# Layer-1 group-norm statistics moved from VectorE bn_stats over y to ScalarE accumulator outputs, with a rewritten normalisation()

A Trainium2 kernel in raw Bass, reviewed for correctness before it was run.

## The reference

~~~python
import numpy as np
import jax
import jax.numpy as jnp
def _softmax(x, axis=-1):
    return jax.nn.softmax(x, axis=axis)
def _gelu(x):
    return jax.nn.gelu(x, approximate=True)
def _silu(x):
    return jax.nn.silu(x)
def _sigmoid(x):
    return jax.nn.sigmoid(x)
def _layernorm(x, axis=-1, eps=1e-5):
    m = jnp.mean(x, axis=axis, keepdims=True)
    v = jnp.var(x, axis=axis, keepdims=True)
    return (x - m) / jnp.sqrt(v + eps)
def _scatter_add(tgt, idx, src, axis=0):
    return tgt.at[idx].add(src)
def _segment_sum(src, seg, n):
    return jax.ops.segment_sum(src, seg, n)
kernel_name = 'mk_conv_preact_d2_conv_nhwc256_836ebb'
def setup_inputs(seed: int = 0):
    np.random.seed(seed)
    _w = jnp.asarray
    def _rec_inputs():
        import jax
        import jax.numpy as jnp
        _gk = jax.random.key(seed)
        x = 7.22e-05 + 1 * jax.random.normal(jax.random.fold_in(_gk, 1), (1, 128, 256, 256), jnp.float32)
        return x
    x = _rec_inputs()
    def _L0_conv_setup():
        import jax, jax.numpy as jnp
        import numpy as np
        QKV_DIM = 256
        C = 32
        N_HEAD = 8
        OUT_DIM = 256
        key = jax.random.key(seed)
        ks = jax.random.split(key, 9)
        hc = N_HEAD * C
        in_data = jax.random.normal(ks[0], (1, 128, 256, QKV_DIM), dtype=jnp.float32)
        nonbatched_bias = jax.random.normal(ks[1], (1, N_HEAD, 256, 256), dtype=jnp.float32)
        s = 1.0 / np.sqrt(QKV_DIM)
        Wq = jax.random.normal(ks[2], (hc, QKV_DIM), dtype=jnp.float32) * s
        Wk = jax.random.normal(ks[3], (hc, QKV_DIM), dtype=jnp.float32) * s
        Wv = jax.random.normal(ks[4], (hc, QKV_DIM), dtype=jnp.float32) * s
        Wg = jax.random.normal(ks[5], (hc, QKV_DIM), dtype=jnp.float32) * 0.02
        gating_bias = jnp.ones((hc,), dtype=jnp.float32)
        Wo = jax.random.normal(ks[6], (OUT_DIM, hc), dtype=jnp.float32) * 0.02
        bo = jnp.zeros((OUT_DIM,), dtype=jnp.float32)
        return {'in_data': in_data, 'nonbatched_bias': nonbatched_bias, 'Wq': Wq, 'Wk': Wk, 'Wv': Wv, 'Wg': Wg, 'gating_bias': gating_bias, 'Wo': Wo, 'bo': bo}
    _L0_conv_all = _L0_conv_setup()
    _L0_conv_in = {k: v for k, v in _L0_conv_all.items() if k in ('nonbatched_bias', 'Wq', 'Wk', 'Wv', 'Wg', 'gating_bias', 'Wo', 'bo', )}
    del _L0_conv_all
    def _L1_conv_setup():
        import jax, jax.numpy as jnp
        import numpy as np
        QKV_DIM = 256
        C = 32
        N_HEAD = 8
        OUT_DIM = 256
        B1, B2, N = (1, 128, 256)
        key = jax.random.key(seed)
        ks = jax.random.split(key, 8)
        hc = N_HEAD * C
        return {'in_data': jax.random.normal(ks[0], (B1, B2, N, QKV_DIM), jnp.float32), 'mask': jnp.ones((B1, B2, N), jnp.float32), 'nonbatched_bias': jax.random.normal(ks[1], (B1, N_HEAD, N, N), jnp.float32), 'w_qkv': jax.random.normal(ks[2], (3 * hc, QKV_DIM), jnp.float32) * (1.0 / np.sqrt(QKV_DIM)), 'w_gate': jax.random.normal(ks[3], (hc, QKV_DIM), jnp.float32) * 0.02, 'gating_bias': jnp.ones((hc,), jnp.float32), 'w_o': jax.random.normal(ks[4], (OUT_DIM, hc), jnp.float32) * 0.02, 'b_o': jnp.zeros((OUT_DIM,), jnp.float32)}
    _L1_conv_all = _L1_conv_setup()
    _L1_conv_in = {k: v for k, v in _L1_conv_all.items() if k in ('mask', 'nonbatched_bias', 'w_qkv', 'w_gate', 'gating_bias', 'w_o', 'b_o', )}
    del _L1_conv_all
    return {
        "x": x,
        "L0_conv_nonbatched_bias": _L0_conv_in["nonbatched_bias"],
        "L0_conv_Wq": _L0_conv_in["Wq"],
        "L0_conv_Wk": _L0_conv_in["Wk"],
        "L0_conv_Wv": _L0_conv_in["Wv"],
        "L0_conv_Wg": _L0_conv_in["Wg"],
        "L0_conv_gating_bias": _L0_conv_in["gating_bias"],
        "L0_conv_Wo": _L0_conv_in["Wo"],
        "L0_conv_bo": _L0_conv_in["bo"],
        "L1_conv_mask": _L1_conv_in["mask"],
        "L1_conv_nonbatched_bias": _L1_conv_in["nonbatched_bias"],
        "L1_conv_w_qkv": _L1_conv_in["w_qkv"],
        "L1_conv_w_gate": _L1_conv_in["w_gate"],
        "L1_conv_gating_bias": _L1_conv_in["gating_bias"],
        "L1_conv_w_o": _L1_conv_in["w_o"],
        "L1_conv_b_o": _L1_conv_in["b_o"],
    }
def reference(x, L0_conv_nonbatched_bias, L0_conv_Wq, L0_conv_Wk, L0_conv_Wv, L0_conv_Wg, L0_conv_gating_bias, L0_conv_Wo, L0_conv_bo, L1_conv_mask, L1_conv_nonbatched_bias, L1_conv_w_qkv, L1_conv_w_gate, L1_conv_gating_bias, L1_conv_w_o, L1_conv_b_o):
    import jax
    import jax.numpy as jnp
    def _L0_conv_ref(in_data, nonbatched_bias, Wq, Wk, Wv, Wg, gating_bias, Wo, bo):
        import jax, jax.numpy as jnp
        import numpy as np
        QKV_DIM = 256
        C = 32
        N_HEAD = 8
        OUT_DIM = 256
        scaling = C ** (-0.5)
        def proj(W):
            y = jnp.einsum('abld,ed->able', in_data, W)
            b1, b2, L, _ = y.shape
            return y.reshape(b1, b2, L, N_HEAD, C).transpose(0, 1, 3, 2, 4)
        q = proj(Wq) * scaling
        k = proj(Wk)
        v = proj(Wv)
        logits = jnp.einsum('abhqc,abhkc->abhqk', q, k)
        logits = logits + nonbatched_bias[:, None]
        weights = jax.nn.softmax(logits, axis=-1)
        wavg = jnp.einsum('abhqk,abhkc->abhqc', weights, v)
        b1, b2, H, L, c = wavg.shape
        wavg = wavg.transpose(0, 1, 3, 2, 4).reshape(b1, b2, L, H * c)
        gate = jax.nn.sigmoid(jnp.einsum('abld,ed->able', in_data, Wg) + gating_bias)
        wavg = gate * wavg
        out = jnp.einsum('able,oe->ablo', wavg, Wo) + bo
        return out
    def _L1_conv_ref(in_data, mask, nonbatched_bias, w_qkv, w_gate, gating_bias, w_o, b_o):
        import jax, jax.numpy as jnp
        import numpy as np
        QKV_DIM = 256
        C = 32
        N_HEAD = 8
        OUT_DIM = 256
        B1, B2, N = (1, 128, 256)
        scaling = C ** (-0.5)
        qkv = jnp.einsum('abnd,ed->abne', in_data, w_qkv)
        q, k, v = jnp.split(qkv, 3, axis=-1)
        def to_heads(t):
            b1, b2, n, _ = t.shape
            return t.reshape(b1, b2, n, N_HEAD, C).transpose(0, 1, 3, 2, 4)
        q, k, v = (to_heads(q) * scaling, to_heads(k), to_heads(v))
        logits = jnp.einsum('abhqd,abhkd->abhqk', q, k)
        mask_bias = (mask[:, :, None, None, :] - 1.0) * 1000000000.0
        logits = logits + mask_bias + nonbatched_bias[:, None]
        weights = jax.nn.softmax(logits, axis=-1)
        weighted_avg = jnp.einsum('abhqk,abhkd->abhqd', weights, v)
        b1, b2, h, n, d = weighted_avg.shape
        weighted_avg = weighted_avg.transpose(0, 1, 3, 2, 4).reshape(b1, b2, n, h * d)
        gate = jax.nn.sigmoid(jnp.einsum('abnd,ed->abne', in_data, w_gate) + gating_bias)
        weighted_avg = gate * weighted_avg
        return jnp.einsum('abne,oe->abno', weighted_avg, w_o) + b_o
    def _gn(v, G=32, eps=1e-5):
        B_, H_, W_, C_ = v.shape
        g = v.reshape(B_, H_, W_, G, C_ // G)
        m = jnp.mean(g, axis=(1, 2, 4), keepdims=True)
        s = jnp.var(g, axis=(1, 2, 4), keepdims=True)
        return ((g - m) / jnp.sqrt(s + eps)).reshape(v.shape)
    def _ln_c(v, eps=1e-6):
        m = jnp.mean(v, axis=-1, keepdims=True)
        s = jnp.var(v, axis=-1, keepdims=True)
        return (v - m) / jnp.sqrt(s + eps)
    def _ln_t(v, eps=1e-5):
        m = jnp.mean(v, axis=-1, keepdims=True)
        s = jnp.var(v, axis=-1, keepdims=True)
        return (v - m) / jnp.sqrt(s + eps)
    def _to_tokens(v):
        B_, H_, W_, C_ = v.shape
        return v.reshape(B_, H_ * W_, C_)
    def _from_tokens(t, like):
        return t.reshape(like.shape)
    x = x + _L0_conv_ref(_gn(x), L0_conv_nonbatched_bias, L0_conv_Wq, L0_conv_Wk, L0_conv_Wv, L0_conv_Wg, L0_conv_gating_bias, L0_conv_Wo, L0_conv_bo)
    x = x + _L1_conv_ref(_gn(x), L1_conv_mask, L1_conv_nonbatched_bias, L1_conv_w_qkv, L1_conv_w_gate, L1_conv_gating_bias, L1_conv_w_o, L1_conv_b_o)
    return x
_drawn_inputs = setup_inputs
def setup_inputs(seed=0):
    import zlib
    import numpy as np
    out = dict(_drawn_inputs(seed))
    spreads = {'L0_conv_gating_bias': (1.0, 0.6),
     'L0_conv_bo': (0.0, 0.1),
     'L1_conv_gating_bias': (1.0, 0.6),
     'L1_conv_b_o': (0.0, 0.1)}
    factors = {'L0_conv_Wg': 26.385, 'L1_conv_w_gate': 23.533}
    for name, (base, spread) in spreads.items():
        noise = np.random.default_rng([zlib.crc32(name.encode()), seed]).standard_normal(out[name].shape)
        drawn = base * np.exp(spread * noise) if base else spread * noise
        out[name] = jnp.asarray(drawn.astype(out[name].dtype))
    for name, factor in factors.items():
        out[name] = (out[name] * factor).astype(out[name].dtype)
    return out
~~~

## The kernel before

This version passed the check below.

Parts that the change does not touch are left out, as marked.

~~~python
import concourse.bass as bass
import concourse.mybir as mybir
from contextlib import ExitStack
ROWS, TOK, CH, HEADS, HC = 128, 256, 256, 8, 32
P = 128
CT = CH // P
TT = TOK // P
HG = HEADS // 4
GROUP = 8
W_SCALE = 256.0
GATED_SCALE = 16.0
V_SCALE = GATED_SCALE / 2
SCALING = HC ** -0.5
COARSE = 2.0 ** 15
FINE = 8.0
MASK_ROW = 96
MAX_K = (96, 98)
EXP_K = 100
GN_EPS = 1e-5
STAT_TOK = 2048
STAT_LOADS = ROWS * TOK // STAT_TOK
EXP_LAG = 4
UNROLL = 4
FIRST_LOOP, LAST_LOOP = 8, 124
def place(h):
    return h % 4 * HG + h // 4
class Row:
    def __init__(self, layer, turns, off):
        self.layer, self.turns, self.off = layer, turns, off
    def plus(self, n):
        return Row(self.layer, self.turns, self.off + n)
    def active(self):
        return not isinstance(self.turns, int) or 0 <= self.off < ROWS
    def index(self):
        return self.turns * UNROLL + self.off
    def ring(self, n):
        return self.off % n
    def count(self, per_row, c):
        return self.turns * (UNROLL * per_row) + ((self.off + self.layer * ROWS) * per_row + c)
    def lap(self, n, per_lap, c):
        return self.turns * (UNROLL // n * per_lap) + ((self.off + self.layer * ROWS) // n * per_lap + c)
def slots(engine, layer, body):
    for s in range(-2, FIRST_LOOP):
        body(Row(layer, 0, s))
    with engine.Fori(FIRST_LOOP // UNROLL, LAST_LOOP // UNROLL) as turns:
        for u in range(UNROLL):
            body(Row(layer, turns, u))
    for s in range(LAST_LOOP, ROWS + 5):
        body(Row(layer, 0, s))
def wait(engine, sem, value, passed=None):
    if isinstance(value, int) and value <= 0:
        return
    engine.wait_ge(sem, value)
    if passed is not None and not isinstance(value, int):
        engine.sem_inc(passed, 1)
def build(nc, a, out):
    f32, f16 = mybir.dt.float32, mybir.dt.float16
    ALU, ACT = mybir.AluOpType, mybir.ActivationFunctionType
    x1 = nc.dram_tensor("layer0_out", (CH, ROWS * TOK), f32, kind="Internal").ap()
    mask_dram = nc.dram_tensor("mask_pieces", (ROWS, 2, TOK), f16, kind="Internal").ap()
    src = [a["xT"], x1]
    dst = [x1, out]
    ctx = ExitStack()
    with ctx:
        def sb(name, shape, dt):
            return ctx.enter_context(nc.sbuf_tensor(name, shape, dt))
        def sem(name):
            return ctx.enter_context(nc.semaphore(name))
        bias_q = sb("bias_q", [P, HEADS, TT, TOK], f32)
        bias_k = sb("bias_k", [P, HEADS, TT, TOK], f32)
        w_hi = [[sb(f"w_hi{l}{m}", [P, CT, CH], f16) for m in "qkvg"] for l in range(2)]
        w_lo = [[sb(f"w_lo{l}{m}", [P, CT, CH], f16) for m in "qkvg"] for l in range(2)]
        w_out_hi = [sb(f"w_out_hi{l}", [P, CT, CH], f16) for l in range(2)]
        w_out_lo = [sb(f"w_out_lo{l}", [P, CT, CH], f16) for l in range(2)]
        out_bias = sb("out_bias", [P, 2, CT], f32)
        gate_bias = sb("gate_bias", [P, 2, CT], f32)
        half_gate_bias = sb("half_gate_bias", [P, 2, CT], f32)
        group_avg = sb("group_avg", [P, P], f32)
        ident = sb("ident", [P, P], f32)
        ones = sb("ones", [P, HC], f32)
        mask_bias = sb("mask_bias", [P, ROWS, TT], f32)
        mask_row = sb("mask_row", [P, TOK], f32)
        mask_pc = sb("mask_pc", [P, 2, TOK], f16)
        stats = sb("stats", [P, CT, ROWS, 6], f32)
        mean_var = sb("mean_var", [P, CT, 2], f32)
        centred = sb("centred", [P, CT], f32)
        spread = sb("spread", [P, CT], f32)
        neg_mean = sb("neg_mean", [P, CT], f32)
        std = sb("std", [P, CT], f32)
        rstd = sb("rstd", [P, CT], f32)
        shift_x = sb("shift_x", [P, CT], f32)
        x_in = sb("x_in", [P, 2, CT, TOK], f32)
        x_norm = sb("x_norm", [P, 2, CT, TOK], f32)
        x_hi = sb("x_hi", [P, 2, CT, TOK], f16)
        x_lo = sb("x_lo", [P, 2, CT, TOK], f16)
        qk_f32 = [sb(f"{m}_f32", [P, 2, HG, TOK], f32) for m in "qk"]
        qk_hi = [sb(f"{m}_hi", [P, 2, HG, TOK], f16) for m in "qk"]
        qk_lo = [sb(f"{m}_lo", [P, 2, HG, TOK], f16) for m in "qk"]
        stack = [sb(f"{m}_stack", [P, 4, HEADS, TOK], f16) for m in "qk"]
        v_sb = sb("v_sb", [P, 4, TT, CH], f32)
        gate_tanh = sb("gate_tanh", [P, 4, HG, TOK], f32)
        row_max = sb("row_max", [P, 2, TT, HEADS], f32)
        coarse = sb("coarse", [HEADS, 2, TOK], f16)
        fine = sb("fine", [HEADS, 2, TOK], f16)
        probs = sb("probs", [P, 2, HEADS, TT, TOK], f32)
        probs_sum = sb("probs_sum", [P, HG, 4, TOK], f32)
        avg = sb("avg", [P, HG, TOK], f32)
        den_turned = sb("den_turned", [P, HG * TOK], f32)
# ... lines 109 to 120 left out
        def bank(name):
            return ctx.enter_context(nc.psum_tensor(name, [P, 2, TOK], f32))
# ... lines 123 to 135 left out
        mask_step = sem("mask_step")
        norm_v, norm_c, norm_avg, norm_std = sem("norm_v"), sem("norm_c"), sem("norm_avg"), sem("norm_std")
        x_loaded = [sem(f"x_loaded{i}") for i in range(2)]
        x_norm_ready, x_hi_ready, x_lo_ready = sem("x_norm_ready"), sem("x_hi_ready"), sem("x_lo_ready")
        q_psum, k_psum, g_psum, v_psum = sem("q_psum"), sem("k_psum"), sem("g_psum"), sem("v_psum")
        qk_psum = [q_psum, k_psum]
        qk_hi_ready = [sem("q_hi_ready"), sem("k_hi_ready")]
        qk_f32_ready = [sem("q_f32_ready"), sem("k_f32_ready")]
        qk_lo_ready = [sem("q_lo_ready"), sem("k_lo_ready")]
        stack_in = [sem(f"stack_in{i}") for i in range(4)]
        STACK_INC = [6 * 16, 8 * 16]
        v_ready, gate_ready = sem("v_ready"), sem("gate_ready")
        max_psum, max_done = sem("max_psum"), sem("max_done")
        coarse_ready, fine_ready = sem("coarse_ready"), sem("fine_ready")
        shift_psum = sem("shift_psum")
        shift_in = [sem(f"shift_in{i}") for i in range(4)]
        SHIFT_INC = [2 * 16, 3 * 16]
        exp_psum, logits_ready = sem("exp_psum"), sem("logits_ready")
        probs_ready, sum_ready = sem("probs_ready"), sem("sum_ready")
        av_psum, den_psum = sem("av_psum"), sem("den_psum")
        avg_ready, den_left = sem("avg_ready"), sem("den_left")
        recip_part_ready, recip_ready = sem("recip_part_ready"), sem("recip_ready")
        gated_ready, out_psum = sem("gated_ready"), sem("out_psum")
        gated_hi_ready, gated_lo_ready = sem("gated_hi_ready"), sem("gated_lo_ready")
        res_in = [sem(f"res_in{i}") for i in range(2)]
        out_left = sem("out_left")
        y_ready, stats_ready = sem("y_ready"), sem("stats_ready")
        y_out = [sem(f"y_out{i}") for i in range(2)]
        def ring4_full(r, incs):
            inc = incs[r.layer]
            if not r.active():
                return 0
            return r.turns * inc + (r.off // 4 * inc + r.layer * (ROWS // 4) * incs[0] + inc)
        def stack_full(r):
            return ring4_full(r, STACK_INC)
        def shift_full(r):
            return ring4_full(r, SHIFT_INC)
        def channel_major(x, first, n):
            return x.rearrange("(c p) t -> p c t", p=P)[:, :, bass.ds(first, n)]
        block = ctx.enter_context(nc.Block())
        @block.sync
        def _(sp):
            sp.dma_start(group_avg[:, :], a["group_avg"]).then_inc(const_in, 16)
            sp.dma_start(ident[:, :], a["ident"]).then_inc(const_in, 16)
            for i, n in enumerate(("L0_conv_gating_bias", "L1_conv_gating_bias")):
                sp.dma_start(gate_bias[:, i, :], a[n]).then_inc(const_in, 16)
            for i, n in enumerate(("L0_conv_bo", "L1_conv_b_o")):
                sp.dma_start(out_bias[:, i, :], a[n]).then_inc(const_in, 16)
            for l in range(2):
                for m in range(4):
                    sp.dma_start(w_stage[:, l, m], a["w_proj"][l, m].rearrange("(c p) e -> p c e", p=P)
# ... lines 187 to 205 left out
            def load_bias_q(l):
                if l:
                    sp.wait_ge(max_done, 8 * ROWS)
                sp.dma_start(bias_q[:, :, :, :], a["bias_q"][l]).then_inc(bias_q_in, 16)
            def load_bias_k(l):
                if l:
                    sp.wait_ge(logits_ready, 8 * ROWS)
                else:
                    sp.wait_ge(stat_used, STAT_LOADS)
                sp.dma_start(bias_k[:, :, :, :], a["bias_k"][l]).then_inc(bias_k_in, 16)
            def slot(s):
                l = s.layer
                if s.active():
                    i = s.ring(4)
                    wait(sp, exp_psum, s.plus(-4).count(8, 8), sp_passed)
                    if l == 1:
                        sp.dma_start(stack[0][MASK_ROW:MASK_ROW + 2, i], a["q_rows"]).then_inc(stack_in[i], 16)
                        sp.dma_start(stack[1][MASK_ROW:MASK_ROW + 2, i],
                                     mask_dram[bass.ds(s.index(), 1)].rearrange("o r t -> (o r) t")
                                     .unsqueeze(1).broadcast_to([2, HEADS, TOK])).then_inc(stack_in[i], 16)
                r = s.plus(-2)
# ... lines 227 to 234 left out
                if s.active():
                    i, b = s.ring(4), s.ring(2)
                    for m, part, ready, where in ((0, qk_hi, qk_hi_ready, (0, 1)), (1, qk_hi, qk_hi_ready, (0, 2)),
                                                  (0, qk_lo, qk_lo_ready, (2,)), (1, qk_lo, qk_lo_ready, (1,))):
                        wait(sp, ready[m], s.count(1, 1), sp_passed)
                        for w in where:
                            sp.dma_start(stack[m][HC * w:HC * (w + 1), i], part[m][:, b]).then_inc(stack_in[i], 16)
                if isinstance(s.turns, int):
                    if l == 0 and s.off == -1:
                        load_bias_q(0)
                        load_bias_k(0)
                    if l == 0 and s.off == ROWS + 1:
                        load_bias_q(1)
                    if l == 0 and s.off == ROWS + 2:
                        load_bias_k(1)
            for l in range(2):
                slots(sp, l, slot)
            for i in range(2):
                sp.wait_ge(y_out[i], 16 * ROWS)
        @block.gpsimd
        def _(pool):
# ... lines 256 to 260 left out
            pool.wait_ge(const_in, 96)
            pool.tensor_scalar(half_gate_bias[:, :, :], gate_bias[:, :, :], 0.5, 1.0, ALU.mult, ALU.mult
                               ).then_inc(gate_bias_ready, 1)
            def slot(s):
                r = s.plus(-5)
                if r.active():
                    b = r.ring(2)
                    wait(pool, out_psum, r.plus(-2).count(1, 1))
                    wait(pool, gated_hi_ready, r.count(1, 1), pool_passed)
                    pool.tensor_tensor(gated_lo[:, b], gated[:, b], gated_hi[:, b], ALU.subtract
                                       ).then_inc(gated_lo_ready, 1)
                r = s.plus(-3)
# ... lines 273 to 278 left out
                if r.active():
                    i = r.ring(2)
                    wait(pool, res_in[i], r.lap(2, 16, 16))
                    wait(pool, out_left, r.count(1, 1), pool_passed)
                    pool.tensor_tensor(y[:, i], y[:, i], attn[:, i], ALU.add).then_inc(y_ready, 1)
                r = s.plus(-4)
                if r.active():
# ... lines 286 to 288 left out
                    pool.tensor_tensor(gated[:, b].rearrange("p g t -> p (g t)"), avg[:, :, :].rearrange("p g t -> p (g t)"),
                                       recip[:, :], ALU.mult).then_inc(gated_ready, 1)
                r = s.plus(-3)
                if r.active():
                    key_sum(r, 1)
                r = s.plus(1)
                if r.active():
# ... lines 296 to 299 left out
                    wait(pool, x_hi_ready, r.count(1, 1), pool_passed)
                    pool.tensor_tensor(x_lo[:, i], x_norm[:, i], x_hi[:, i], ALU.subtract).then_inc(x_lo_ready, 1)
            def low_half(r, m):
                b = r.ring(2)
# ... lines 304 to 306 left out
                wait(pool, stack_in[q.ring(4)], stack_full(q), pool_passed)
                pool.tensor_tensor(qk_lo[m][:, b], qk_f32[m][:, b], qk_hi[m][:, b], ALU.subtract
                                   ).then_inc(qk_lo_ready[m], 1)
            def key_sum(r, g):
                wait(pool, probs_ready, r.count(4, 2 * g + 2), pool_passed)
                wait(pool, den_psum, r.plus(-1).count(2, g + 1), pool_passed)
                pr = probs[:, r.ring(2), 4 * g:4 * (g + 1)]
                pool.tensor_tensor(probs_sum[:, g], pr[:, :, 0, :], pr[:, :, 1, :], ALU.add).then_inc(sum_ready, 1)
            for l in range(2):
                slots(pool, l, slot)
        @block.scalar
        def _(act):
            act.wait_ge(w_in, 16 * 8)
            for l in range(2):
                for m in range(4):
                    act.activation(w_hi[l][m][:, :, :], w_stage[:, l, m], ACT.Copy, scale=W_SCALE
                                   ).then_inc(w_hi_ready, 1)
            act.wait_ge(w_out_in, 32)
            for l in range(2):
                act.activation(w_out_hi[l][:, :, :], w_out_stage[:, l], ACT.Copy, scale=W_SCALE).then_inc(w_hi_ready, 1)
            def exponentials(r, g, tiles):
                l, i = r.layer, r.ring(2)
                if 0 in tiles:
                    wait(act, logits_ready, r.count(8, 4 * g + 4), act_passed)
                for t in tiles:
                    pr = probs[:, i, 4 * g:4 * (g + 1), t, :]
                    if l:
                        act.activation(pr, pr, ACT.Exp, bias=mask_bias[:, bass.ds(r.index(), 1), t]
                                       ).then_inc(probs_ready, 1)
                    else:
                        act.activation(pr, pr, ACT.Exp).then_inc(probs_ready, 1)
            def split(r, m):
                b = r.ring(2)
                ps = (pa, pb)[m]
                scale = (SCALING if m == 0 else 1.0) / W_SCALE
                act.wait_ge(qk_psum[m], r.count(1, 1))
                q = r.plus(-2)
                wait(act, stack_in[q.ring(4)], stack_full(q))
                wait(act, qk_lo_ready[m], r.plus(-2).count(1, 1))
                act.activation(qk_hi[m][:, b], ps[:, :, :], ACT.Copy, scale=scale).then_inc(qk_hi_ready[m], 1)
                act.activation(qk_f32[m][:, b], ps[:, :, :], ACT.Copy, scale=scale).then_inc(qk_f32_ready[m], 1)
            def slot(s):
                l = s.layer
# ... lines 350 to 353 left out
                if r.active():
                    i = r.ring(2)
                    wait(act, x_norm_ready, r.plus(-2).count(1, 1), act_passed)
                    act.dma_start(x_in[:, i], channel_major(src[l], r.index() * TOK, TOK)).then_inc(x_loaded[i], 16)
                r = s.plus(-2)
                if r.active():
# ... lines 360 to 362 left out
                    wait(act, shift_in[q.ring(4)], shift_full(q))
                    act.activation(coarse[:, i], shift_ps, ACT.Copy, scale=-FINE / COARSE).then_inc(coarse_ready, 1)
                r = s.plus(-3)
                if r.active():
                    exponentials(r, 0, [1])
                r = s.plus(-4)
                if r.active():
                    i = r.ring(2)
                    wait(act, y_out[i], r.plus(-2).lap(2, 16, 16), act_passed)
                    if l == 0:
                        wait(act, stats_ready, r.plus(-2).count(1, 1), act_passed)
                    act.dma_start(y[:, i], channel_major(src[l], r.index() * TOK, TOK)).then_inc(res_in[i], 16)
                if s.active():
                    split(s, 0)
                    split(s, 1)
                r = s.plus(1)
                if r.active():
                    i = r.ring(2)
                    if r.off == 0 and isinstance(r.turns, int):
                        act.wait_ge(norm_v, 6 * (l + 1))
                        act.wait_ge(w_lo_ready, 10)
                    wait(act, x_lo_ready, r.plus(-2).count(1, 1))
                    act.wait_ge(x_loaded[i], r.lap(2, 16, 16))
                    for c in range(CT):
                        op = act.activation(x_norm[:, i, c], x_in[:, i, c], ACT.Identity,
                                            bias=shift_x[:, c:c + 1], scale=rstd[:, c:c + 1])
                    op.then_inc(x_norm_ready, 1)
                r = s.plus(-5)
                if r.active():
                    i = r.ring(2)
                    act.wait_ge(out_psum, r.count(1, 1))
                    wait(act, y_ready, r.plus(-2).count(1, 1))
                    for c in range(CT):
                        op = act.activation(attn[:, i, c], pa[:, c, :], ACT.Identity, bias=out_bias[:, l, c:c + 1],
                                            scale=1.0 / (W_SCALE * GATED_SCALE))
                    op.then_inc(out_left, 1)
                r = s.plus(-3)
                if r.active():
                    exponentials(r, 1, [0, 1])
                if s.active():
                    if s.off == 0 and isinstance(s.turns, int) and l == 0:
                        act.wait_ge(gate_bias_ready, 1)
                    act.wait_ge(g_psum, s.count(1, 1))
                    wait(act, avg_ready, s.plus(-4).count(1, 1))
                    for g in range(HG):
                        op = act.activation(gate_tanh[:, s.ring(4), g], pb[:, g, :], ACT.Tanh,
                                            bias=half_gate_bias[:, l, g:g + 1], scale=0.5 / W_SCALE)
                    op.then_inc(gate_ready, 1)
                r = s.plus(1)
                if r.active():
                    i = r.ring(2)
                    act.wait_ge(x_norm_ready, r.count(1, 1))
                    wait(act, g_psum, r.plus(-2).count(1, 1))
                    wait(act, v_psum, r.plus(-2).count(1, 1))
                    act.activation(x_hi[:, i], x_norm[:, i], ACT.Copy).then_inc(x_hi_ready, 1)
                r = s.plus(-5)
                if r.active():
                    i = r.ring(2)
                    wait(act, y_ready, r.count(1, 1), act_passed)
                    act.dma_start(channel_major(dst[l], r.index() * TOK, TOK), y[:, i]).then_inc(y_out[i], 16)
                r = s.plus(-4)
                if r.active():
                    b = r.ring(2)
                    act.wait_ge(gated_ready, r.count(1, 1))
                    wait(act, out_psum, r.plus(-2).count(1, 1))
                    act.activation(gated_hi[:, b], gated[:, b], ACT.Copy).then_inc(gated_hi_ready, 1)
                if s.active():
                    act.wait_ge(v_psum, s.count(1, 1))
                    wait(act, av_psum, s.plus(-4).count(2, 2))
                    act.activation(v_sb[:, s.ring(4)], pa[:, :, :], ACT.Copy, scale=V_SCALE / W_SCALE).then_inc(v_ready, 1)
                if l == 1 and isinstance(s.turns, int) and s.off == 1:
                    for i in range(2):
                        act.wait_ge(y_out[i], 16 * (ROWS // 2))
                    act.wait_ge(stats_ready, ROWS)
            for l in range(2):
                act.wait_ge(norm_avg, 2 * l + 2)
                act.wait_ge(norm_v, 6 * l + 4)
                act.activation(std[:, :], spread[:, :], ACT.Sqrt).then_inc(norm_std, 1)
                act.preload_act_table_set("exp_and_others")
                if l:
                    for i in range(2):
                        act.wait_ge(y_out[i], 16 * (ROWS // 2 - 2))
                slots(act, l, slot)
        @block.vector
        def _(dve):
            for l in range(2):
                for m in range(4):
                    dve.wait_ge(w_hi_ready, 4 * l + m + 1)
                    dve.scalar_tensor_tensor(out=w_lo[l][m][:, :, :], in0=w_stage[:, l, m], scalar=W_SCALE,
                                             in1=w_hi[l][m][:, :, :], op0=ALU.mult, op1=ALU.subtract
                                             ).then_inc(w_lo_ready, 1)
            for l in range(2):
                dve.wait_ge(w_hi_ready, 8 + l + 1)
                dve.scalar_tensor_tensor(out=w_out_lo[l][:, :, :], in0=w_out_stage[:, l], scalar=W_SCALE,
                                         in1=w_out_hi[l][:, :, :], op0=ALU.mult, op1=ALU.subtract
                                         ).then_inc(w_lo_ready, 1)
            n = STAT_TOK // 512
            with dve.Fori(0, STAT_LOADS // 2) as c:
                for i in range(2):
                    dve.wait_ge(stat_in[i], c * 16 + 16)
                    for ct in range(CT):
                        for t in range(n):
                            op = dve.bn_stats(stats[:, ct, bass.ds(c * (2 * n) + (i * n + t), 1), :],
                                              x_stat[i][:, ct, t * 512:(t + 1) * 512])
                    op.then_inc(stat_used, 1)
            dve.wait_ge(mask_in, 32)
            for t in (mask_bias[:, :, :], mask_row[:, :]):
                op = dve.tensor_scalar(t, t, -1.0, 1e9, ALU.add, ALU.mult)
            op.then_inc(mask_step, 1)
            dve.wait_ge(mask_step, 1)
            dve.tensor_scalar(mask_pc[:, 0, :], mask_row[:, :], 1.0 / COARSE, None, ALU.mult).then_inc(mask_step, 1)
            dve.wait_ge(mask_step, 2)
            dve.scalar_tensor_tensor(out=mask_row[:, :], in0=mask_pc[:, 0, :], scalar=-COARSE, in1=mask_row[:, :],
                                     op0=ALU.mult, op1=ALU.add).then_inc(mask_fine_ready, 1)
            dve.wait_ge(mask_fine_ready, 1)
            dve.tensor_scalar(mask_pc[:, 1, :], mask_row[:, :], 1.0 / FINE, None, ALU.mult).then_inc(mask_step, 1)
            def normalisation(l):
                chunks = ROWS if l else ROWS * TOK // 512
                if l:
                    dve.wait_ge(stats_ready, ROWS)
                else:
                    dve.wait_ge(stat_used, STAT_LOADS)
                for c in range(CT):
                    op = dve.bn_aggr(mean_var[:, c, :], stats[:, c, 0:chunks, :].rearrange("p a b -> p (a b)"))
                op.then_inc(norm_v, 1)
                dve.wait_ge(norm_avg, 2 * l + 1)
                dve.tensor_tensor(centred[:, :], pa[:, 0, 0:CT], mean_var[:, :, 0], ALU.subtract).then_inc(norm_v, 1)
                dve.tensor_scalar(neg_mean[:, :], pa[:, 0, 0:CT], -1.0, None, ALU.mult)
                dve.wait_ge(norm_v, 6 * l + 2)
                dve.tensor_tensor(centred[:, :], centred[:, :], centred[:, :], ALU.mult).then_inc(norm_v, 1)
                dve.wait_ge(norm_v, 6 * l + 3)
                dve.tensor_tensor(mean_var[:, :, 1], mean_var[:, :, 1], centred[:, :], ALU.add).then_inc(norm_c, 1)
                dve.wait_ge(norm_avg, 2 * l + 2)
                dve.tensor_scalar(spread[:, :], pb[:, 0, 0:CT], GN_EPS, None, ALU.add).then_inc(norm_v, 1)
                dve.wait_ge(norm_std, l + 1)
                dve.reciprocal(rstd[:, :], std[:, :]).then_inc(norm_v, 1)
                dve.wait_ge(norm_v, 6 * l + 5)
                dve.tensor_tensor(shift_x[:, :], neg_mean[:, :], rstd[:, :], ALU.mult).then_inc(norm_v, 1)
            def maxima(r, h):
                i = r.ring(2)
                if h == 0 and isinstance(r.turns, int) and r.off == 0:
                    dve.wait_ge(bias_q_in, 16 * (r.layer + 1))
                if h == 0:
                    wait(dve, shift_psum, r.plus(-2).count(1, 1))
                wait(dve, max_psum, r.count(8, h + 1), dve_passed)
                for t in range(TT):
                    op = dve.tensor_tensor_reduce(out=max_bank[h % 2][:, t, :], in0=max_bank[h % 2][:, t, :],
                                                  in1=bias_q[:, h, t, :], scale=1.0 / FINE, scalar=-3.0e38,
                                                  op0=ALU.add, op1=ALU.max, accum_out=row_max[:, i, t, place(h):place(h) + 1])
                op.then_inc(max_done, 1)
            def logits(r, h):
                if h == 0 and isinstance(r.turns, int) and r.off == 0:
                    dve.wait_ge(bias_k_in, 16 * (r.layer + 1))
                dve.wait_ge(exp_psum, r.count(8, h + 1))
                if h % 4 == 0:
                    wait(dve, av_psum, r.plus(-2).count(2, h // 4 + 1))
                    wait(dve, sum_ready, r.plus(-2).count(2, h // 4 + 1))
                dve.tensor_tensor(probs[:, r.ring(2), h], exp_bank[h % 2][:, :, :], bias_k[:, h], ALU.add
                                  ).then_inc(logits_ready, 1)
            def fine_shift(r):
                i = r.ring(2)
                dve.wait_ge(coarse_ready, r.count(1, 1))
                dve.scalar_tensor_tensor(out=fine[:, i], in0=coarse[:, i], scalar=COARSE / FINE, in1=shift_ps,
                                         op0=ALU.mult, op1=ALU.add).then_inc(fine_ready, 1)
            def gated_average(r):
                dve.wait_ge(av_psum, r.count(2, 2))
                dve.wait_ge(gate_ready, r.count(1, 1))
                wait(dve, gated_ready, r.plus(-1).count(1, 1))
                dve.scalar_tensor_tensor(out=avg[:, :, :], in0=gate_tanh[:, r.ring(4)], scalar=1.0,
                                         in1=av_bank[:, :, :], op0=ALU.add, op1=ALU.mult).then_inc(avg_ready, 1)
            def turn_denominator(r):
                dve.wait_ge(den_psum, r.count(2, 2))
# ... lines 535 to 541 left out
                dve.transpose(recip[:, :].rearrange("p (b o) -> p b o", o=HC),
                              recip_part[:, :].unsqueeze(2).broadcast_to([P, HG * TOK // HC, HC])
                              ).then_inc(recip_ready, 1)
            def slot(s):
                l = s.layer
                for step in range(8):
                    if s.plus(-1).active():
                        maxima(s.plus(-1), step)
                    if step == 3 and s.plus(-4).active():
                        turn_denominator(s.plus(-4))
                    h = (step + EXP_LAG) % 8
                    r = s.plus(-3 if step < 8 - EXP_LAG else -2)
                    if r.active():
                        logits(r, h)
                    if step == 1 and s.plus(-2).active():
                        fine_shift(s.plus(-2))
                    r = s.plus(-4)
                    if r.active():
                        if step == 2:
                            gated_average(r)
                        if step == 3:
                            invert(r)
                        if step == 4:
                            turn_reciprocal(r)
                    r = s.plus(-5)
                    if step in (6, 7) and l == 0 and r.active():
                        dve.wait_ge(y_ready, r.count(1, 1))
                        c = step - 6
                        op = dve.bn_stats(stats[:, c, bass.ds(r.index(), 1), :], y[:, r.ring(2), c])
                        if c == CT - 1:
                            op.then_inc(stats_ready, 1)
            for l in range(2):
                normalisation(l)
                slots(dve, l, slot)
        @block.tensor
        def _(pe):
            pe.wait_ge(const_in, 96)
            pe.wait_ge(zeroed, 3)
            pe.wait_ge(w_lo_ready, 10)
            def project(r, m, ps, tile, last):
                l, b = r.layer, r.ring(2)
                terms = [(w, x, c) for w, x in ((w_hi, x_hi), (w_lo, x_hi), (w_hi, x_lo)) for c in range(CT)]
                cut = slice(tile * P, (tile + 1) * P)
                for n, (w, x, c) in enumerate(terms):
                    if m == 2:
                        lhs, rhs = x[:, b, c, cut], w[l][m][:, c, :]
                    else:
                        lhs, rhs = w[l][m][:, c, cut], x[:, b, c, :]
                    op = pe.matmul(ps[:, tile, :], lhs, rhs, start=(n == 0), stop=(n == len(terms) - 1))
                if last is not None:
                    op.then_inc(last, 1)
            def logits(r, h, of_max):
                i = r.ring(4)
                q, k = stack[0][:, i, place(h)], stack[1][:, i, place(h)]
                if of_max:
                    wait(pe, max_done, r.count(8, h - 1))
                    n, bank_, done = MAX_K[r.layer], max_bank[h % 2], max_psum
                    for t in range(TT):
                        op = pe.matmul(bank_[:, t, :], q[0:n, t * P:(t + 1) * P], k[0:n, :], start=True, stop=True)
                else:
                    wait(pe, logits_ready, r.count(8, h - 1))
                    n, bank_, done = EXP_K, exp_bank[h % 2], exp_psum
# ... lines 604 to 642 left out
            def slot(s):
                for step in range(8):
                    r = s.plus(-2)
                    if step == 1 and r.active():
                        maxima_rows(r)
                    r = s.plus(-1)
                    if r.active():
                        if step == 0:
                            i = r.ring(4)
                            pe.wait_ge(stack_in[i], stack_full(r))
                        logits(r, step, True)
                    h = (step + EXP_LAG) % 8
                    r = s.plus(-3 if step < 8 - EXP_LAG else -2)
                    if r.active():
                        if h == 0:
                            pe.wait_ge(shift_in[r.ring(4)], shift_full(r))
                        logits(r, h, False)
                    r = s.plus(-4)
                    if step == 0 and r.active():
                        average(r, 1)
                    if step == 1 and s.active():
                        wait(pe, v_ready, s.plus(-1).count(1, 1))
                        pe.wait_ge(x_hi_ready, s.count(1, 1))
                        pe.wait_ge(x_lo_ready, s.count(1, 1))
                        project(s, 0, pa, 0, None)
                        project(s, 0, pa, 1, q_psum)
                    if step == 2 and s.active():
                        wait(pe, gate_ready, s.plus(-1).count(1, 1))
                        wait(pe, fine_ready, s.plus(-2).count(1, 1))
                        project(s, 1, pb, 0, None)
                        project(s, 1, pb, 1, k_psum)
                    r = s.plus(-5)
                    if step == 3 and r.active():
                        if s.active():
                            pe.wait_ge(qk_f32_ready[0], s.count(1, 1))
                        else:
                            pe.wait_ge(v_ready, (s.layer + 1) * ROWS)
                            wait(pe, out_left, r.plus(-1).count(1, 1))
                        pe.wait_ge(gated_lo_ready, r.count(1, 1))
                        output(r, 0)
                        output(r, 1)
                    if step == 4 and s.active():
                        pe.wait_ge(qk_f32_ready[1], s.count(1, 1))
                        project(s, 3, pb, 0, None)
                        project(s, 3, pb, 1, g_psum)
                    r = s.plus(-3)
                    if step == 5 and r.active():
                        average(r, 0)
                    if step == 6 and s.active():
                        pe.wait_ge(qk_f32_ready[0], s.count(1, 1))
                        wait(pe, out_left, s.plus(-5).count(1, 1))
                        project(s, 2, pa, 0, None)
                    if step == 7 and s.active():
                        project(s, 2, pa, 1, v_psum)
            for l in range(2):
                pe.wait_ge(norm_v, 6 * l + 1)
                pe.matmul(pa[:, 0, 0:CT], group_avg[:, :], mean_var[:, :, 0], start=True, stop=True).then_inc(norm_avg, 1)
                pe.wait_ge(norm_c, l + 1)
                pe.matmul(pb[:, 0, 0:CT], group_avg[:, :], mean_var[:, :, 1], start=True, stop=True).then_inc(norm_avg, 1)
                slots(pe, l, slot)
def kernel(**inputs):
# ... lines 704 to 706 left out
    def get(name):
        return np.asarray(inputs[name])
    x = np.ascontiguousarray(get("x")[0].transpose(2, 0, 1).reshape(CH, ROWS * TOK))
    qkv = get("L1_conv_w_qkv").reshape(3, CH, CH)
    projections = [[get("L0_conv_Wq"), get("L0_conv_Wk"), get("L0_conv_Wv"), get("L0_conv_Wg")],
                   [qkv[0], qkv[1], qkv[2], get("L1_conv_w_gate")]]
    def by_channel(w):
        return w.T.reshape(CH, HG, 4, HC).transpose(0, 1, 3, 2).reshape(CH, CH)
    bias = np.stack([get("L0_conv_nonbatched_bias")[0], get("L1_conv_nonbatched_bias")[0]])
    mask = get("L1_conv_mask")[0]
    stack_rows = np.zeros((4, HEADS, TOK), np.float16)
# ... lines 718 to 737 left out
    aps = {name: nc.dram_tensor("in_" + name, v.shape, mybir.dt.from_np(v.dtype), kind="ExternalInput").ap()
           for name, v in arrays.items()}
    out = nc.dram_tensor("out", (CH, ROWS * TOK), mybir.dt.float32, kind="ExternalOutput").ap()
# ... lines 741 to 744 left out
~~~

## The change

The change takes the per-row `bn_stats` work off the busy vector engine. While layer 0 runs, ScalarE keeps a row sum of the attention output through `accum_out` on the existing Identity evacuation. It also keeps a row sum of squares of `y` about an estimated centre, the channel mean of x plus the output bias. After the layer, VectorE reduces the two [P, CT, ROWS] tables and rebuilds the per-channel mean and variance, so that the group averaging downstream stays the same.

~~~diff
--- before.py
+++ after.py
@@ -54,8 +54,9 @@
     if passed is not None and not isinstance(value, int):
         engine.sem_inc(passed, 1)
 def build(nc, a, out):
     f32, f16 = mybir.dt.float32, mybir.dt.float16
+    AXIS = mybir.AxisListType
     ALU, ACT = mybir.AluOpType, mybir.ActivationFunctionType
     x1 = nc.dram_tensor("layer0_out", (CH, ROWS * TOK), f32, kind="Internal").ap()
     mask_dram = nc.dram_tensor("mask_pieces", (ROWS, 2, TOK), f16, kind="Internal").ap()
     src = [a["xT"], x1]
@@ -80,9 +81,17 @@
         ones = sb("ones", [P, HC], f32)
         mask_bias = sb("mask_bias", [P, ROWS, TT], f32)
         mask_row = sb("mask_row", [P, TOK], f32)
         mask_pc = sb("mask_pc", [P, 2, TOK], f16)
-        stats = sb("stats", [P, CT, ROWS, 6], f32)
+        stats = sb("stats", [P, CT, ROWS * TOK // 512, 6], f32)
+        row_sum = sb("row_sum", [P, CT, ROWS], f32)
+        row_square = sb("row_square", [P, CT, ROWS], f32)
+        squares = sb("squares", [P, TOK], f32)
+        mean_x = sb("mean_x", [P, CT], f32)
+        centre = sb("centre", [P, CT], f32)
+        neg_centre = sb("neg_centre", [P, CT], f32)
+        layer_sum = sb("layer_sum", [P, CT], f32)
+        layer_square = sb("layer_square", [P, CT], f32)
         mean_var = sb("mean_var", [P, CT, 2], f32)
         centred = sb("centred", [P, CT], f32)
         spread = sb("spread", [P, CT], f32)
         neg_mean = sb("neg_mean", [P, CT], f32)
@@ -158,9 +167,9 @@
         gated_ready, out_psum = sem("gated_ready"), sem("out_psum")
         gated_hi_ready, gated_lo_ready = sem("gated_hi_ready"), sem("gated_lo_ready")
         res_in = [sem(f"res_in{i}") for i in range(2)]
         out_left = sem("out_left")
-        y_ready, stats_ready = sem("y_ready"), sem("stats_ready")
+        y_ready, stats_ready, centre_ready = sem("y_ready"), sem("stats_ready"), sem("centre_ready")
         y_out = [sem(f"y_out{i}") for i in range(2)]
         def ring4_full(r, incs):
             inc = incs[r.layer]
             if not r.active():
@@ -392,10 +401,11 @@
                     i = r.ring(2)
                     act.wait_ge(out_psum, r.count(1, 1))
                     wait(act, y_ready, r.plus(-2).count(1, 1))
                     for c in range(CT):
+                        kept = {"accum_out": row_sum[:, c, bass.ds(r.index(), 1)]} if l == 0 else {}
                         op = act.activation(attn[:, i, c], pa[:, c, :], ACT.Identity, bias=out_bias[:, l, c:c + 1],
-                                            scale=1.0 / (W_SCALE * GATED_SCALE))
+                                            scale=1.0 / (W_SCALE * GATED_SCALE), **kept)
                     op.then_inc(out_left, 1)
                 r = s.plus(-3)
                 if r.active():
                     exponentials(r, 1, [0, 1])
@@ -419,8 +429,15 @@
                 if r.active():
                     i = r.ring(2)
                     wait(act, y_ready, r.count(1, 1), act_passed)
                     act.dma_start(channel_major(dst[l], r.index() * TOK, TOK), y[:, i]).then_inc(y_out[i], 16)
+                    if l == 0:
+                        if r.off == 0 and isinstance(r.turns, int):
+                            act.wait_ge(centre_ready, 2)
+                        for c in range(CT):
+                            op = act.activation(squares[:, :], y[:, i, c], ACT.Square, bias=neg_centre[:, c:c + 1],
+                                                accum_out=row_square[:, c, bass.ds(r.index(), 1)])
+                        op.then_inc(stats_ready, 1)
                 r = s.plus(-4)
                 if r.active():
                     b = r.ring(2)
                     act.wait_ge(gated_ready, r.count(1, 1))
@@ -476,16 +493,34 @@
                                      op0=ALU.mult, op1=ALU.add).then_inc(mask_fine_ready, 1)
             dve.wait_ge(mask_fine_ready, 1)
             dve.tensor_scalar(mask_pc[:, 1, :], mask_row[:, :], 1.0 / FINE, None, ALU.mult).then_inc(mask_step, 1)
             def normalisation(l):
-                chunks = ROWS if l else ROWS * TOK // 512
                 if l:
+                    n = ROWS * TOK
                     dve.wait_ge(stats_ready, ROWS)
+                    dve.tensor_reduce(layer_sum[:, :], row_sum[:, :, :], AXIS.X, ALU.add)
+                    dve.tensor_reduce(layer_square[:, :], row_square[:, :, :], AXIS.X, ALU.add).then_inc(centre_ready, 1)
+                    dve.wait_ge(centre_ready, 3)
+                    dve.tensor_scalar(layer_sum[:, :], layer_sum[:, :], 1.0 / n, None, ALU.mult).then_inc(centre_ready, 1)
+                    dve.wait_ge(centre_ready, 4)
+                    dve.tensor_tensor(mean_var[:, :, 0], layer_sum[:, :], mean_x[:, :], ALU.add)
+                    dve.tensor_tensor(centred[:, :], layer_sum[:, :], out_bias[:, 0, :], ALU.subtract
+                                      ).then_inc(centre_ready, 1)
+                    dve.wait_ge(centre_ready, 5)
+                    dve.tensor_tensor(centred[:, :], centred[:, :], centred[:, :], ALU.mult).then_inc(centre_ready, 1)
+                    dve.wait_ge(centre_ready, 6)
+                    dve.scalar_tensor_tensor(out=mean_var[:, :, 1], in0=layer_square[:, :], scalar=1.0 / n,
+                                             in1=centred[:, :], op0=ALU.mult, op1=ALU.subtract).then_inc(norm_v, 1)
                 else:
                     dve.wait_ge(stat_used, STAT_LOADS)
-                for c in range(CT):
-                    op = dve.bn_aggr(mean_var[:, c, :], stats[:, c, 0:chunks, :].rearrange("p a b -> p (a b)"))
-                op.then_inc(norm_v, 1)
+                    for c in range(CT):
+                        op = dve.bn_aggr(mean_var[:, c, :], stats[:, c, :, :].rearrange("p a b -> p (a b)"))
+                    op.then_inc(norm_v, 1)
+                    dve.wait_ge(norm_v, 1)
+                    dve.tensor_copy(mean_x[:, :], mean_var[:, :, 0])
+                    dve.tensor_tensor(centre[:, :], mean_var[:, :, 0], out_bias[:, 0, :], ALU.add).then_inc(centre_ready, 1)
+                    dve.wait_ge(centre_ready, 1)
+                    dve.tensor_scalar(neg_centre[:, :], centre[:, :], -1.0, None, ALU.mult).then_inc(centre_ready, 1)
                 dve.wait_ge(norm_avg, 2 * l + 1)
                 dve.tensor_tensor(centred[:, :], pa[:, 0, 0:CT], mean_var[:, :, 0], ALU.subtract).then_inc(norm_v, 1)
                 dve.tensor_scalar(neg_mean[:, :], pa[:, 0, 0:CT], -1.0, None, ALU.mult)
                 dve.wait_ge(norm_v, 6 * l + 2)
@@ -562,15 +597,8 @@
                         if step == 3:
                             invert(r)
                         if step == 4:
                             turn_reciprocal(r)
-                    r = s.plus(-5)
-                    if step in (6, 7) and l == 0 and r.active():
-                        dve.wait_ge(y_ready, r.count(1, 1))
-                        c = step - 6
-                        op = dve.bn_stats(stats[:, c, bass.ds(r.index(), 1), :], y[:, r.ring(2), c])
-                        if c == CT - 1:
-                            op.then_inc(stats_ready, 1)
             for l in range(2):
                 normalisation(l)
                 slots(dve, l, slot)
         @block.tensor
~~~

## The check

The check is the build for the chip, then a run in the instruction-level simulator with its race detector on. The run must end, and the outputs must be finite and agree with the reference within bounds. The ways it can end:

A. it passes
B. a data race: two accesses to the same memory (SBUF, PSUM or DRAM) that nothing orders, a PSUM bank conflict among them
C. a semaphore race: a wait that different increments can meet, or an increment or clear that is not ordered with a wait and can change what the wait sees
D. deadlock or hang: instructions wait on each other for ever, whether the build finds the cycle, the simulator stops, or the run times out
E. NaN or inf turns up in an output or on the way
F. wrong values: finite, but they differ from the reference by more than the check allows
G. a read of memory that was never written or still holds another tile's data, or an access out of bounds
H. the build refuses the kernel: no space, an operand or instruction that the hardware rules do not allow, or a check of the builder such as low-precision accumulation
I. the chip stops the program with an error

## The review, before the run

**Algebra.** `row_sum` accumulates the Identity results, so it includes `out_bias`. `layer_sum / n` is therefore the mean of the whole attention output, and adding `mean_x` gives the mean of y. The squares are taken about c = mean_x + out_bias. The variance is E[(y-c)^2] - (mean_y - c)^2, and mean_y - c = `layer_sum - out_bias`, as coded. The subtracted term is small, so there is no bad cancellation. n = ROWS * TOK = 32768 is right. Safe.

**Shapes and space.** `stats` now has 128*256/512 = 64 chunks. The load loop's largest index is 7*8 + 4 + 3 = 63. `stats` falls from 6144 to 3072 bytes per partition, against about 3 KiB of new tables. Every element of `row_sum` and `row_square` is written for r.index() 0..127 before the reduce. Safe.

**Semaphore counts.**
- `norm_v` still gets six increments per layer: layer 0's first comes from `bn_aggr`, layer 1's from the final `scalar_tensor_tensor`. The PE wait of 6*l+1 holds.
- `centre_ready` reaches 2 in layer 0, then 3, 4, 5, 6. Each wait follows its own increment, and ACT's wait for 2 is met before slot 5.
- `stats_ready` is now incremented by ACT, once per row. The residual load of row s-4 waits for row s-6, whose Square ran in slot s-1. There is no cycle.
- DVE's wait for ROWS is met in slot 132, the last in the range.

**y and PSUM.** Square reads `y` after `y_ready`. The next DMA into that buffer waits for `stats_ready` of row r-2 as well as for `y_out`. PE's layer-1 write into `pa` follows `norm_v` 7, which follows `stats_ready` 128, which follows ACT's last read of `pa`. Safe.

**squares.** It is a scratch output written twice per row with no wait. Both writers are ScalarE, in order, and nothing reads it. This is a same-engine write after write and is probably accepted.

**ScalarE function.** Square is a cheap function that should sit in the active set. The [P,1] bias and the `accum_out` at a register-held column follow patterns already used for `mask_bias`. The positional order in `tensor_reduce(..., AXIS.X, ALU.add)` carries a small build risk.

**out_bias, the least trusted place.** Layer 0's `normalisation` now has VectorE read it:

`dve.tensor_tensor(centre[:, :], mean_var[:, :, 0], out_bias[:, 0, :], ALU.add)`

The writer is SP's `sp.dma_start(out_bias[:, i, :], a[n]).then_inc(const_in, 16)`. The DMA's own signal is `const_in` reaching 96 (six DMAs of 16).

The waits on `const_in` in the shown code are `pool.wait_ge(const_in, 96)` and `pe.wait_ge(const_in, 96)`. Before the new read, DVE has waited on:
- `w_hi_ready`: ACT, which itself waited only for `w_in` and `w_out_in`;
- `stat_in` and `mask_in`: other DMAs;
- `mask_step`, `mask_fine_ready`, `stat_used` and `norm_v` 1: all its own increments.

None of these descends from `const_in`. The first DVE wait that does is `dve.wait_ge(norm_avg, 2 * l + 1)`, through PE, and it stands after the read.

The old reader of `out_bias` was ScalarE in slot 5. It was covered by `norm_avg`, and again by `gate_bias_ready`. The change adds a reader on an engine with no such edge.

The Trainium skill's "DMA: Bandwidth & Descriptors" states that completion is not FIFO per issuing engine and that only the full semaphore count shows the data has landed. The kernel's per-buffer pairs (`x_loaded[i]`, `stat_in[i]`, `y_out[i]`) are built for the same rule.

In time, the bias lands long before sixteen 2 MiB statistics loads finish, so the values would come out right. A detector that goes by ordering edges could still report the pair. An unseen wait in SP's left-out lines, placed before the statistics or mask loads, could close it, but those loads have no evident need for one.

The second read, in layer 1, is ordered by the earlier `norm_avg` waits.

Chances: A 25%, B 61%, C 2%, D 2%, E 1%, F 2%, G 2%, H 4%, I 1%.

Forecast: B.

## The result

The version failed with a data race.

~~~text
RaceCondition: Single-core race (core 0)
WRITE(squares) without proper synchronization with prior op WRITE(squares) which is Activation instruction #104, but this WRITE is only synchronized with Activation instructions through #97.
Prior Instruction I-2139 : ACT Activation wait:S[centre_ready]>=2 out=[dt.float32@squares_set:[[256, 128], [1, 256]], dt.float32@row_square_set:[[256, 128], [1, 1]]] in=[dt.float32@y_set:[[1024, 128], [1, 256]], dt.float32@neg_centre_set:[[2, 128], [1, 1]], 1, 0] func=ActivationFunctionType.Square 
Current Instruction I-2140 : ACT Activation out=[dt.float32@squares_set:[[256, 128], [1, 256]], dt.float32@row_square_set+128:[[256, 128], [1, 1]]] in=[dt.float32@y_set+256:[[1024, 128], [1, 256]], dt.float32@neg_centre_set+1:[[2, 128], [1, 1]], 1, 0] func=ActivationFunctionType.Square  update:S[stats_ready]++1
~~~

## The repair

A later version passed the same check. Against the failing version:

~~~diff
--- before.py
+++ after.py
@@ -79,19 +79,18 @@
         group_avg = sb("group_avg", [P, P], f32)
         ident = sb("ident", [P, P], f32)
         ones = sb("ones", [P, HC], f32)
         mask_bias = sb("mask_bias", [P, ROWS, TT], f32)
         mask_row = sb("mask_row", [P, TOK], f32)
         mask_pc = sb("mask_pc", [P, 2, TOK], f16)
         stats = sb("stats", [P, CT, ROWS * TOK // 512, 6], f32)
         row_sum = sb("row_sum", [P, CT, ROWS], f32)
         row_square = sb("row_square", [P, CT, ROWS], f32)
-        squares = sb("squares", [P, TOK], f32)
         mean_x = sb("mean_x", [P, CT], f32)
         centre = sb("centre", [P, CT], f32)
         neg_centre = sb("neg_centre", [P, CT], f32)
         layer_sum = sb("layer_sum", [P, CT], f32)
         layer_square = sb("layer_square", [P, CT], f32)
         mean_var = sb("mean_var", [P, CT, 2], f32)
         centred = sb("centred", [P, CT], f32)
         spread = sb("spread", [P, CT], f32)
         neg_mean = sb("neg_mean", [P, CT], f32)
@@ -395,18 +394,22 @@
                     for c in range(CT):
                         op = act.activation(x_norm[:, i, c], x_in[:, i, c], ACT.Identity,
                                             bias=shift_x[:, c:c + 1], scale=rstd[:, c:c + 1])
                     op.then_inc(x_norm_ready, 1)
                 r = s.plus(-5)
                 if r.active():
                     i = r.ring(2)
                     act.wait_ge(out_psum, r.count(1, 1))
                     wait(act, y_ready, r.plus(-2).count(1, 1))
+                    if l == 0:
+                        wait(act, stats_ready, r.plus(-2).count(1, 1))
+                    else:
+                        act.wait_ge(stats_ready, ROWS)
                     for c in range(CT):
                         kept = {"accum_out": row_sum[:, c, bass.ds(r.index(), 1)]} if l == 0 else {}
                         op = act.activation(attn[:, i, c], pa[:, c, :], ACT.Identity, bias=out_bias[:, l, c:c + 1],
                                             scale=1.0 / (W_SCALE * GATED_SCALE), **kept)
                     op.then_inc(out_left, 1)
                 r = s.plus(-3)
                 if r.active():
                     exponentials(r, 1, [0, 1])
                 if s.active():
@@ -428,19 +431,19 @@
                 r = s.plus(-5)
                 if r.active():
                     i = r.ring(2)
                     wait(act, y_ready, r.count(1, 1), act_passed)
                     act.dma_start(channel_major(dst[l], r.index() * TOK, TOK), y[:, i]).then_inc(y_out[i], 16)
                     if l == 0:
                         if r.off == 0 and isinstance(r.turns, int):
                             act.wait_ge(centre_ready, 2)
                         for c in range(CT):
-                            op = act.activation(squares[:, :], y[:, i, c], ACT.Square, bias=neg_centre[:, c:c + 1],
+                            op = act.activation(attn[:, i, c], y[:, i, c], ACT.Square, bias=neg_centre[:, c:c + 1],
                                                 accum_out=row_square[:, c, bass.ds(r.index(), 1)])
                         op.then_inc(stats_ready, 1)
                 r = s.plus(-4)
                 if r.active():
                     b = r.ring(2)
                     act.wait_ge(gated_ready, r.count(1, 1))
                     wait(act, out_psum, r.plus(-2).count(1, 1))
                     act.activation(gated_hi[:, b], gated[:, b], ACT.Copy).then_inc(gated_hi_ready, 1)
                 if s.active():
~~~

## Which parts matter

Each of these was run through the same check:

- only the part of the repair at lines 404 to 404 (from `for c in range(CT):`) of the failing version: failed with a data race, as before
- only the part of the repair at lines 437 to 437 (from `op = act.activation(squares[:, :], y[:, i, c], ACT.Square, bias=neg_ce`) of the failing version: passed the check

## Why

**The fault.** The lines are in the new ScalarE loop of layer 0:

`for c in range(CT):`
`op = act.activation(squares[:, :], y[:, i, c], ACT.Square, bias=neg_centre[:, c:c + 1],`

`squares` is declared `[P, TOK]` and carries no `c` index. With CT = 2, both activations of a row write the same 128 × 256 elements. They are issued one after the other. Only the second carries an increment (`op.then_inc(stats_ready, 1)`), and no wait stands between them.

**How the message arises.**
- The prior instruction, I-2139, carries `wait:S[centre_ready]>=2`. The code issues that wait only under `r.off == 0 and isinstance(r.turns, int)`. It is therefore row 0, in slot 5, with c = 0, and it writes `row_square_set` with no offset.
- The current instruction, I-2140, writes `row_square_set+128`. That is one table of 128 rows further, so it is row 0 with c = 1.
- Both write `squares_set` over its full extent.
- The tool says that the second write is synchronised with ScalarE only through Activation #97, while the first write is #104. ScalarE has not waited on anything that proves #104 finished. For this detector, program order on ScalarE does not order these two overlapping writes.

So the first row to reach the loop already fails. The `accum_out` targets are separate columns and are not part of the complaint.

**Why the neighbouring loops pass.** The other two-step ScalarE loops index their output by the loop variable: `x_norm[:, i, c]`, `attn[:, i, c]`, `gate_tanh[:, s.ring(4), g]`. Consecutive writes there do not overlap.

**What removes it.** The run with only line 437 changed passed. That line sends the unwanted squares to `attn[:, i, c]`. The two writes of a row now go to different halves, so the conflicting pair no longer exists. It has not merely been hidden.

Reusing `attn` is safe through edges that the failing version already had:
- GpSimd reads `attn[:, i]` in `pool.tensor_tensor(y[:, i], y[:, i], attn[:, i], ALU.add).then_inc(y_ready, 1)`. The Square follows `wait(act, y_ready, r.count(1, 1), act_passed)`.
- The Identity of row r in slot r+5 overwrites what the Square of row r-2 wrote in slot r+3. In slot r+4 the residual load of row r has already done `wait(act, stats_ready, r.plus(-2).count(1, 1), act_passed)`.
- Layer 1 first writes `attn` in slot 5, after `act.wait_ge(stats_ready, ROWS)` in slot 1.

**What does not matter.** The new `stats_ready` waits inserted before line 404 failed as before on their own, and the version without them passed. They state at the point of reuse an order that the residual load and the slot-1 wait already give. Deleting the `squares` declaration only frees 1 KiB per partition. With line 437 changed nothing uses the buffer.

**What is not settled.** Which instruction is #97, and through which semaphore ScalarE had seen it, is not shown. The VectorE read of `out_bias` in layer 0 is unchanged in the repaired version, which passes, so the check does not object to it. What orders that read against its DMA is not traced here. A `squares` buffer of `[P, CT, TOK]` indexed by `c` would also separate the two writes of a row (not run).

## On a chip

No harm is to be expected; only the checker objects. The change introduces `squares` and nothing in it reads the buffer, while the sums go to separate columns of `row_square`, so the order of the two writes cannot alter a result. This rests on the code; no chip run is shown.

## The review in hindsight

The letter was right but the cause was wrong. The forecast of B rested on VectorE's read of `out_bias`, and the repaired version keeps that read and passes.

The review did look at the real fault and closed it too early: "Both writers are ScalarE, in order, and nothing reads it. This is a same-engine write after write and is probably accepted." It assumed without a check that issue order on one engine counts as order for the detector, and that a missing reader makes the overlap acceptable. The second point concerns the values, which a race check on writes does not weigh.

The code hinted against the first point, though the two waits named next also guard a read of the earlier result. VectorE waits on its own increments before it rewrites `centred` in place (`dve.wait_ge(norm_v, 6 * l + 2)`), and ScalarE waits on its own `x_norm_ready` before it reads `x_norm`. The other loops that issue two activations in a row give each its own slice. Among the printed loops of that kind, `squares[:, :]` was the one output without an index, and that could be seen before any run.

The `out_bias` argument said that a wait in the left-out lines could close it. It was still given most of the weight, while the conflict that was fully visible got "probably".

## What to carry to other kernels

When an instruction is used only for its accumulator output, its main output is still a write and the race detector counts it. For this detector, two back-to-back ScalarE instructions that dump into the same scratch buffer need separate slices, or a wait or an explicit drain between them, even if nothing ever reads the scratch. If a live buffer is borrowed as the dump target, check both edges: its last reader must be done before the dump, and the dump must be done before the next real write.
